# A change to a kernel

A Trainium2 kernel in raw Bass. Each change is traced through the code before it is run; then its result is given, and at the end why.

## The inputs

From the reference program:

~~~python
kernel_name = 'mk_seq_preln_d1_jaxref_r4_7b5705'
_drawn_inputs = setup_inputs
def setup_inputs(seed: int=0):
    np.random.seed(seed)
    _w = jnp.asarray
    def _L0_attn_setup():
        import jax, jax.numpy as jnp
        import numpy as np
        D_MODEL = 512
        N_HEADS = 32
        N_KV_HEADS = 8
        D_K = D_MODEL // N_HEADS
        REPS = N_HEADS // N_KV_HEADS
        B, S = (2, 512)
        key = jax.random.key(seed)
        ks = jax.random.split(key, 6)
        sd = 1.0 / np.sqrt(D_MODEL)
        return {'x': jax.random.normal(ks[0], (B, S, D_MODEL), jnp.float32), 'Wq': jax.random.normal(ks[1], (D_MODEL, N_HEADS * D_K), jnp.float32) * sd, 'bq': jnp.zeros((N_HEADS * D_K,), jnp.float32), 'Wk': jax.random.normal(ks[2], (D_MODEL, N_KV_HEADS * D_K), jnp.float32) * sd, 'bk': jnp.zeros((N_KV_HEADS * D_K,), jnp.float32), 'Wv': jax.random.normal(ks[3], (D_MODEL, N_KV_HEADS * D_K), jnp.float32) * sd, 'bv': jnp.zeros((N_KV_HEADS * D_K,), jnp.float32), 'Wo': jax.random.normal(ks[4], (N_HEADS * D_K, D_MODEL), jnp.float32) * sd, 'bo': jnp.zeros((D_MODEL,), jnp.float32)}
    _L0_attn_in = _L0_attn_setup()
    def _L0_ffn_setup():
        import jax, jax.numpy as jnp
        import numpy as np
        NUM_EXPERTS_PER_TOK = 2
        key = jax.random.key(seed)
        k1, k2, k3, k4 = jax.random.split(key, 4)
        B, S, D, O, E = (4, 512, 512, 512, 8)
        x = jax.random.normal(k1, (B, S, D), dtype=jnp.float32)
        gate_w = jax.random.normal(k2, (E, D), dtype=jnp.float32) * (1.0 / np.sqrt(D))
        expert_w = jax.random.normal(k3, (E, O, D), dtype=jnp.float32) * (1.0 / np.sqrt(D))
        expert_b = jax.random.normal(k4, (E, O), dtype=jnp.float32) * 0.01
        return {'x': x, 'gate_w': gate_w, 'expert_w': expert_w, 'expert_b': expert_b}
    _L0_ffn_in = _L0_ffn_setup()
    _d = {'L0_attn_x': _L0_attn_in['x'], 'L0_attn_Wq': _L0_attn_in['Wq'], 'L0_attn_bq': _L0_attn_in['bq'], 'L0_attn_Wk': _L0_attn_in['Wk'], 'L0_attn_bk': _L0_attn_in['bk'], 'L0_attn_Wv': _L0_attn_in['Wv'], 'L0_attn_bv': _L0_attn_in['bv'], 'L0_attn_Wo': _L0_attn_in['Wo'], 'L0_attn_bo': _L0_attn_in['bo'], 'L0_ffn_gate_w': _L0_ffn_in['gate_w'], 'L0_ffn_expert_w': _L0_ffn_in['expert_w'], 'L0_ffn_expert_b': _L0_ffn_in['expert_b']}
    _x0 = _d['L0_attn_x']
    _d['L0_attn_x'] = jax.random.normal(jax.random.fold_in(jax.random.key(seed), 1), (1, 2048, 512), dtype=_x0.dtype)
    del _x0
    return _d
def setup_inputs(seed=0):
    import zlib
    import numpy as np
    out = dict(_drawn_inputs(seed))
    spreads = {'L0_attn_bq': (0.0, 0.312),
     'L0_attn_bk': (0.0, 0.8),
     'L0_attn_bv': (0.0, 0.1),
     'L0_attn_bo': (0.0, 0.1)}
    factors = {'L0_ffn_expert_b': 8.0}
    for name, (base, spread) in spreads.items():
        noise = np.random.default_rng([zlib.crc32(name.encode()), seed]).standard_normal(out[name].shape)
        drawn = base * np.exp(spread * noise) if base else spread * noise
        out[name] = jnp.asarray(drawn.astype(out[name].dtype))
    for name, factor in factors.items():
        out[name] = (out[name] * factor).astype(out[name].dtype)
    return out
~~~

## The kernel

This version passes the check below. Parts that the changes do not touch are left out, as marked.

~~~python
from contextlib import ExitStack
import concourse.bass as bass
from concourse import mybir
ALU = mybir.AluOpType
ACT = mybir.ActivationFunctionType
AX = mybir.AxisListType
F32 = mybir.dt.float32
BF16 = mybir.dt.bfloat16
U32 = mybir.dt.uint32
F32R = mybir.dt.float32r
P = 128
EPS = 1e-5
def preln_attention_moe(nc, x, Wq, bq, Wk, bk, Wv, bv, Wo, bo, gate_w, expert_w, expert_b, out):
    _, T, D = x.shape
    E = gate_w.shape[1]
    KVD = Wk.shape[1]
    DK = 16
    G = KVD // DK
    REP = D // KVD
    KD = D // P
    CH = 512
    NC = T // CH
    TT = CH // P
    NKT = T // P
    NKC = T // CH
    N = G * NC
    SCALE = DK ** -0.5
    Q_PART = [0, 1, 2, 0, 1, 0]
    K_PART = [0, 0, 0, 1, 1, 2]
    NTERM = len(Q_PART)
    CROW = NTERM * DK
    SROW = CROW + 3
    SLOTS = 8
    LEAD = 2
    PRING = 16
    UNITS = NKT * REP
    MUNITS = REP * TT * NKC // 2
    q_parts = nc.dram_tensor("q_parts", [3, D, T], BF16).ap()
    k_parts = nc.dram_tensor("k_parts", [3, KVD, T], BF16).ap()
    heads_out = nc.dram_tensor("heads_out", [N + 1, P, TT * REP * DK], F32).ap()
    x_t = x.rearrange("a (n p) d -> p (a n) d", p=P)
    out_t = out.rearrange("a (n p) d -> p (a n) d", p=P)
    with ExitStack() as ctx:
        def sb(name, shape, dt=F32):
            return ctx.enter_context(nc.sbuf_tensor(name, shape, dt))
        def sem(name):
            return ctx.enter_context(nc.semaphore(name))
        bank = ctx.enter_context(nc.psum_tensor("bank", [P, 8, CH], F32))
        v_cur = sb("v_cur", [P, NKT, 2 * DK])
        wo_hi = sb("wo_hi", [P, KD, D], F32R)
        wg_sb = sb("wg_sb", [P, KD, E])
        wg_hi = sb("wg_hi", [P, KD, E], F32R)
        wg_lo = sb("wg_lo", [P, KD, E], F32R)
        be_sb = sb("be_sb", [P, D])
        ident = sb("ident", [P, P])
# ... lines 56 to 65 left out
        eps_sb = sb("eps_sb", [P, 1])
# ... lines 67 to 71 left out
        o_acc = sb("o_acc", [P, CH])
# ... lines 73 to 83 left out
        g_pad = sb("g_pad", [P, 2, P])
        g_padT = sb("g_padT", [P, 2, P])
        def in_turn(*turns):
            made = []
            for turn in turns:
                with ExitStack() as stack:
                    made.append([stack.enter_context(nc.sbuf_tensor(name, shape, dt)) for name, shape, dt in turn])
            return made
        with nc.sbuf_tensor("we_raw", [P, E, KD, D], F32) as we_raw:
            pass
        we_lo = sb("we_lo", [P, E, KD, D], F32R)
        with nc.sbuf_tensor("wo_raw", [P, KD, D], F32) as wo_raw:
            pass
        wo_lo = sb("wo_lo", [P, KD, D], F32R)
# ... lines 98 to 102 left out
        x2_all = sb("x2_all", [P, NKT, D])
        EA = 6
        we_hi_a = sb("we_hi_a", [P, EA, KD, D], F32R)
        (atT_hi, atT_lo, at), (we_hi_b, x2T_hi, x2T_lo) = in_turn(
            [("atT_hi", [P, KD, CH], F32R), ("atT_lo", [P, KD, CH], F32R), ("at", [P, TT, D], F32)],
            [("we_hi_b", [P, E - EA, KD, D], F32R), ("x2T_hi", [P, 2, KD, P], F32R), ("x2T_lo", [P, 2, KD, P], F32R)])
        def we_hi(e):
            return we_hi_a[:, e, :, :] if e < EA else we_hi_b[:, e - EA, :, :]
        x_all = arena_q[:, 0:8192].rearrange("p (n d) -> p n d", d=D)
# ... lines 112 to 123 left out
        probs = arena_p[:, :].rearrange("p (r s) -> p r s", r=PRING)
        x_dma = [sem(f"x_dma{c}") for c in range(NC)]
        x_ready = sem("x_ready")
        wa_dma = sem("wa_dma")
        wc_dma = sem("wc_dma")
        consts = sem("consts")
        pool_step = sem("pool_step")
        mv_ready = sem("mv_ready")
        std_ready = sem("std_ready")
        xn_ready = sem("xn_ready")
        t_full = sem("t_full")
        t_evac = sem("t_evac")
        proj_full = sem("proj_full")
# ... lines 137 to 147 left out
        s_full = sem("s_full")
        p_ready = sem("p_ready")
        pv_done = sem("pv_done")
        v_ready = sem("v_ready")
# ... lines 152 to 162 left out
        rec_ready = sem("rec_ready")
        onorm_ready = sem("onorm_ready")
        o_dma = sem("o_dma")
        at_dma = sem("at_dma")
        xr_dma = sem("xr_dma")
        xb_ready = sem("xb_ready")
        wo_split = sem("wo_split")
        we_split = sem("we_split")
        wlo_ready = sem("wlo_ready")
        elo_ready = sem("elo_ready")
        at_full = sem("at_full")
        at_hi = sem("at_hi")
# ... lines 175 to 197 left out
        YU = E + 1
        YR = 3
        block = ctx.enter_context(nc.Block())
        @block.gpsimd
        def _(pool):
            pool.memset(ident[:, :], 0.0).then_inc(pool_step, 1)
            pool.memset(g_pad[:, :, :], 0.0).then_inc(consts, 1)
            pool.memset(be_sb[:, :], 0.0).then_inc(pool_step, 1)
            pool.memset(eps_sb[:, :], EPS).then_inc(consts, 1)
            pool.memset(v_cur[:, :, DK:2 * DK], 1.0).then_inc(consts, 1)
            pool.memset(o_acc[:, :], 1.0).then_inc(consts, 1)
            pool.iota(iota_f[:, :], [[1, E]], base=0, channel_multiplier=0,
                      allow_small_or_imprecise_dtypes=True).then_inc(consts, 1)
            pool.wait_ge(pool_step, 2)
            pool.affine_select(out=ident[:, :], in_=ident[:, :], compare_op=ALU.not_equal, fill=1.0,
                               base=0, pattern=[[-1, P]], channel_multiplier=1).then_inc(consts, 1)
            pool.dma_start(wo_raw[:, :, :], Wo.rearrange("(k p) n -> p k n", p=P)).then_inc(wc_dma, 16)
            pool.dma_start(wg_sb[:, :, :], gate_w.rearrange("(k p) n -> p k n", p=P)).then_inc(wc_dma, 16)
            pool.dma_start(be_sb[0:E, :], expert_b).then_inc(wc_dma, 16)
            pool.dma_start(bo_sb[:, :], bo.partition_broadcast(P)).then_inc(wc_dma, 16)
            for e in range(E):
                pool.dma_start(we_raw[:, e, :, :],
                               expert_w[e].rearrange("(k p) n -> p k n", p=P)).then_inc(wc_dma, 16)
            pool.wait_ge(consts, 6)
            pool.memset(k_st[CROW:SROW, 0, :], 1.0).then_inc(ones_ready, 1)
            pool.wait_ge(parts_stored, 1 + 16 * 5 * NC)
            pool.wait_ge(ones_ready, 1)
            pool.memset(k_st[CROW:SROW, 1:G, :], 1.0).then_inc(ones_ready, 1)
            pool.wait_ge(ones_ready, 2)
            pool.wait_ge(v_evac, 1 + NC)
            with pool.Fori(0, G) as g:
                pool.wait_ge(pv_done, PRING // REP + NKT * NC * g)
                pool.tensor_copy(v_cur[:, :, 0:DK], v_all[:, :, bass.ds(g * DK, DK)]).then_inc(v_ready, 1)
            pool.wait_ge(wc_dma, 16 * (4 + E))
            with pool.Fori(0, NC) as c:
                pool.wait_ge(xr_dma, 16 * (c + 1))
                for t in range(TT):
                    tile = x2_all[:, bass.ds(c * TT + t, 1), :].squeeze(1)
                    pool.tensor_tensor(tile, tile, bo_sb[:, :], ALU.add).then_inc(xb_ready, 1)
        @block.sync
        def _(sp):
            for c in range(NC):
                sp.dma_start(x_all[:, c * TT:(c + 1) * TT, :], x_t[:, c * TT:(c + 1) * TT, :]).then_inc(x_dma[c], 16)
            for c in range(NC):
                sp.wait_ge(x_dma[c], 16)
                sp.sem_inc(x_ready, 1)
            def wait_first(s, value):
                sp.wait_ge(s, value)
                sp.sem_inc(sp_passed, 1)
            def store_parts(c, u):
                wait_first(parts_ready, 5 * c + u + 1)
                dst = k_parts if u == 0 else q_parts[:, (u - 1) * P:u * P, :]
                sp.dma_start(dst[:, :, bass.ds(c * CH, CH)].rearrange("a p s -> p a s"),
                             parts[:, u, :, :]).then_inc(parts_stored, 16)
# ... lines 252 to 254 left out
            def load_keys(groups, done):
                for t in range(NTERM):
                    src = k_parts[K_PART[t]].rearrange("(g d) s -> d g s", d=DK)
                    sp.dma_start(k_st[t * DK:(t + 1) * DK, groups, :], src[:, groups, :]).then_inc(done, 16)
            def load_queries(j):
                g, qc, slot = j // NC, j % NC, j % SLOTS
                for t in range(NTERM):
                    src = q_parts[Q_PART[t]].rearrange("(f d) s -> d f s", d=DK)
                    sp.dma_start(q_st[t * DK:(t + 1) * DK, bass.ds(slot, 1), :, :].squeeze(1),
                                 src[:, bass.ds(g * REP, REP), bass.ds(qc * CH, CH)]).then_inc(q_dma, 16)
                wait_first(q_dma, 16 * NTERM * (j + 1))
            def place_shift(j):
                wait_first(shift_ready, j + 1)
                for a in range(3):
                    dst = q_st[CROW + a:CROW + a + 1, bass.ds(j % SLOTS, 1), :, :].squeeze(1)
                    sp.dma_start(dst.rearrange("o h (t q) -> o (h t) q", t=TT),
                                 shift[:, a, :]).then_inc(shift_dma, 16)
                wait_first(shift_dma, 1 + 48 * (j + 1))
            def store_heads(i):
                wait_first(onorm_ready, 1 + i + 1)
                sp.dma_start(heads_out[bass.ds(i, 1)].squeeze(0),
                             o_norm[:, :, :, :].rearrange("p t h d -> p (t h d)")).then_inc(o_dma, 16)
            store_parts(NC - 1, 0)
            sp.wait_ge(parts_stored, 1 + 16 * (5 * (NC - 1) + 1))
            load_keys(slice(0, 1), k0_dma)
            for j in range(LEAD):
                load_queries(j)
            for u in range(1, 5):
                store_parts(NC - 1, u)
            sp.wait_ge(parts_stored, 1 + 16 * 5 * NC)
            load_keys(slice(1, G), kr_dma)
            with sp.Fori(LEAD, SLOTS) as j:
                load_queries(j)
            place_shift(0)
            with sp.Fori(0, N - SLOTS) as i:
                store_heads(i)
                place_shift(i + 1)
                wait_first(s_full, UNITS * (i + 1))
                load_queries(i + SLOTS)
            with sp.Fori(N - SLOTS, N - 1) as i:
                store_heads(i)
                place_shift(i + 1)
            with sp.Fori(N - 1, N + 1) as i:
                store_heads(i)
            sp.wait_ge(s_full, UNITS * N)
            with sp.Fori(0, NC) as c:
                sp.dma_start(x2_all[:, bass.ds(c * TT, TT), :], x_t[:, bass.ds(c * TT, TT), :]).then_inc(xr_dma, 16)
                wait_first(xr_dma, 16 * (c + 1))
            sp.wait_ge(o_dma, 1 + 16 * (N + 1))
            def load_heads(c):
                for g in range(G):
                    sp.dma_start(at[:, :, g * REP * DK:(g + 1) * REP * DK],
                                 heads_out[bass.ds(c + g * NC + 1, 1)].squeeze(0).rearrange(
                                     "p (t f) -> p t f", t=TT)).then_inc(at_dma, 16)
            load_heads(0)
            with sp.Fori(1, NC) as c:
                wait_first(at_full, TT * c)
                load_heads(c)
            with sp.Fori(0, NKT) as n:
                wait_first(y_done, YR + YU * (n + 1))
                sp.dma_start(out_t[:, bass.ds(n, 1), :], x2_all[:, bass.ds(n, 1), :]).then_inc(out_dma, 16)
            sp.wait_ge(out_dma, 16 * NKT)
        @block.scalar
        def _(act):
            for s, n in ((t_evac, 2), (proj_evac, 5), (p_ready, 2)):
                act.sem_inc(s, n)
            act.dma_start(wk_sb[:, :, :], Wk.rearrange("(k p) n -> p k n", p=P)).then_inc(wa_dma, 16)
            act.dma_start(wq_sb[:, :, :], Wq.rearrange("(k p) n -> p k n", p=P)).then_inc(wa_dma, 16)
            act.dma_start(wv_sb[:, :, :], Wv.rearrange("(k p) n -> p k n", p=P)).then_inc(wa_dma, 16)
            act.dma_start(bq_sb[:, :], bq).then_inc(wa_dma, 16)
            act.dma_start(bk_sb[:, :], bk).then_inc(wa_dma, 16)
            for t in range(TT):
                act.dma_start(bv_sb[:, t, :], bv.partition_broadcast(P)).then_inc(wa_dma, 16)
            act.wait_ge(consts, 6)
            def evacuate_transposes(n, dst, t):
                act.wait_ge(t_full, n + 1)
                act.activation(dst[:, :, t * P:(t + 1) * P],
                               bank[:, 6 + t % 2, :].rearrange("p (k s) -> p k s", k=KD),
                               ACT.Copy).then_inc(t_evac, 1)
            act.wait_ge(wa_dma, 16 * 9)
            def deviation(c):
                act.wait_ge(mv_ready, c + 1)
                act.activation(std[:, :], mv[:, :, 1], ACT.Sqrt, bias=eps_sb[:, 0:1]).then_inc(std_ready, 1)
            def project_chunk(c, last):
                for t in range(TT):
                    evacuate_transposes(c * TT + t, xT, t)
                if not last:
                    deviation(c + 1)
                act.wait_ge(parts_stored, 1 + 16 * 5 * c)
                for u in range(5):
                    act.wait_ge(proj_full, 5 * c + u + 1)
                    bias = bk_sb[:, 0:1] if u == 0 else bq_sb[:, u - 1:u]
                    act.activation(qf[:, u, :], bank[:, u, :], ACT.Identity, bias=bias).then_inc(proj_evac, 1)
                    act.wait_ge(proj_evac, 5 + 5 * c + u + 1)
                    act.activation(parts[:, u, 0, :], qf[:, u, :], ACT.Copy).then_inc(hi_ready, 1)
            deviation(0)
            with act.Fori(0, NC - 1) as c:
                project_chunk(c, False)
            project_chunk(NC - 1, True)
            act.activation(exp_warm[:, :], eps_sb[:, :], ACT.Exp)
            with act.Fori(0, N) as i:
                for u in range(UNITS):
                    act.wait_ge(s_full, UNITS * i + u + 1)
                    if u % REP == 0:
                        act.wait_ge(pv_done, NKT * i + u // REP + 1)
                    act.activation(probs[:, u % PRING, :], bank[:, u % 2, :],
                                   ACT.Exp, scale=SCALE).then_inc(p_ready, 1)
            def hi(dst, src):
                return act.activation(dst, src, ACT.Copy)
            act.wait_ge(wc_dma, 16 * (4 + E))
            hi(wo_hi[:, :, :], wo_raw[:, :, :]).then_inc(wo_split, 1)
            hi(wg_hi[:, :, :], wg_sb[:, :, :]).then_inc(wo_split, 1)
            act.wait_ge(pv_done, PRING // REP + NKT * N)
            for e in range(EA):
                hi(we_hi(e), we_raw[:, e, :, :]).then_inc(we_split, 1)
            with act.Fori(0, NC) as c:
                for t in range(TT):
                    act.wait_ge(at_full, TT * c + t + 1)
                    hi(atT_hi[:, :, t * P:(t + 1) * P],
                       bank[:, 6 + t % 2, :].rearrange("p (k s) -> p k s", k=KD)).then_inc(at_hi, 1)
            act.wait_ge(mv2_ready, NC)
            act.activation(std2[:, :], mv2[:, :, 1], ACT.Sqrt, bias=eps_sb[:, 0:1]).then_inc(std2_ready, 1)
            act.wait_ge(wo_full, NKT)
            for e in range(EA, E):
                hi(we_hi(e), we_raw[:, e, :, :]).then_inc(we_split, 1)
            def gate_tile(n, b):
                act.wait_ge(xt_full, n + 1)
                hi(x2T_hi[:, b, :, :], bank[:, 6, :].rearrange("p (k s) -> p k s", k=KD)).then_inc(xt_hi, 1)
                act.wait_ge(gd_ready, n + 1)
                act.activation(g_exp[:, b, 1:2], g_exp[:, b, 0:1], ACT.Exp).then_inc(ge_ready, 1)
                act.wait_ge(gT_full, n + 1)
                act.activation(g_padT[:, b, :], bank[:, 7, P:2 * P], ACT.Copy).then_inc(gT_evac, 1)
            with act.Fori(0, NKT // 2) as m:
                for b in range(2):
                    gate_tile(2 * m + b, b)
        @block.tensor
        def _(pe):
            pe.wait_ge(consts, 6)
            def transpose_tile(n, src, ready, t):
                pe.wait_ge(ready, n[0])
                pe.wait_ge(t_evac, n[1])
                for k in range(KD):
                    mm = pe.transpose(bank[:, 6 + t % 2, k * P:(k + 1) * P], src[:, t, k * P:(k + 1) * P], ident[:, :])
                mm.then_inc(t_full, 1)
            pe.wait_ge(wa_dma, 16 * 9)
            with pe.Fori(0, NC) as c:
                for t in range(TT):
                    transpose_tile((c * TT + t + 1, c * TT + t + 1), xn, xn_ready, t)
                pe.wait_ge(t_evac, 2 + TT * (c + 1))
                for u in range(5):
                    pe.wait_ge(proj_evac, 5 * c + u + 1)
                    for k in range(KD):
                        w = wk_sb[:, k, :] if u == 0 else wq_sb[:, k, (u - 1) * P:u * P]
                        mm = pe.matmul(bank[:, u, :], w, xT[:, k, :], start=(k == 0), stop=(k == KD - 1))
                    mm.then_inc(proj_full, 1)
                pe.wait_ge(v_evac, c + 1)
                for t in range(TT):
                    for k in range(KD):
                        mm = pe.matmul(bank[:, 5, t * KVD:(t + 1) * KVD], xT[:, k, t * P:(t + 1) * P],
                                       wv_sb[:, k, :], start=(k == 0), stop=(k == KD - 1))
                mm.then_inc(v_full, 1)
            def max_unit(j, m):
                h, qt, half = m // (2 * TT), m // 2 % TT, m % 2
                pe.wait_ge(m_done, MUNITS * j + m + 1)
                qo = (j % SLOTS) * (REP * CH) + h * CH + qt * P
                for q in range(2):
                    mm = pe.matmul(bank[:, 2 + 2 * (m % 2) + q, :], q_flat[0:CROW, bass.ds(qo, P)],
                                   k_flat[0:CROW, bass.ds((j // NC) * T + (2 * half + q) * CH, CH)],
                                   start=True, stop=True)
                mm.then_inc(m_full, 1)
            def max_transpose(j):
                pe.wait_ge(maxq_ready, j + 1)
                pe.transpose(bank[0:REP * TT, 7, 0:P], max_q[:, :], ident[:, :]).then_inc(mT_full, 1)
            def score_unit(i, u):
                kt, h = u // REP, u % REP
                pe.wait_ge(p_ready, UNITS * i + u + 1)
                qo = (i % SLOTS) * (REP * CH) + h * CH
                pe.matmul(bank[:, u % 2, :], k_flat[0:SROW, bass.ds((i // NC) * T + kt * P, P)],
                          q_flat[0:SROW, bass.ds(qo, CH)], start=True, stop=True).then_inc(s_full, 1)
            def value_product(i, kt):
                pe.wait_ge(p_ready, 2 + UNITS * i + REP * (kt + 1))
                for h in range(REP):
                    mm = pe.matmul(bank[32 * h:32 * h + 32, 6, :], v_cur[:, kt, :],
                                   probs[:, (REP * kt + h) % PRING, :],
                                   start=(kt == 0), stop=(kt == NKT - 1))
                mm.then_inc(pv_done, 1)
            def output_transpose(i):
                pe.wait_ge(o_ready, i + 1)
                pe.wait_ge(neg_ready, min(i, N - 1) + 2 if isinstance(i, int) else i + 2)
                for t in range(TT):
                    mm = pe.transpose(bank[:, 7, t * P:(t + 1) * P], o_acc[:, t * P:(t + 1) * P], ident[:, :])
                mm.then_inc(oT_full, 1)
# ... lines 447 to 458 left out
            def round_(i, with_max, with_shift):
                pe.wait_ge(shift_dma, 1 + 48 * (i + 1))
                if with_max:
                    pe.wait_ge(q_dma, 16 * NTERM * (i + LEAD + 1))
                pe.wait_ge(v_ready, i // NC + 1)
                for kt in range(NKT):
                    score_unit(i, REP * kt)
                    score_unit(i, REP * kt + 1)
                    if with_max:
                        max_unit(i + LEAD, 2 * kt)
                    if with_max and kt < NKT - 1:
                        max_unit(i + LEAD, 2 * kt + 1)
                    score_unit(i, REP * kt + 2)
                    score_unit(i, REP * kt + 3)
                    if with_max and kt == NKT - 1:
                        max_unit(i + LEAD, 2 * kt + 1)
                    if kt >= 1:
                        if kt == 1:
                            pe.wait_ge(o_ready, i + 1)
                        value_product(i, kt - 1)
                    if kt == 2:
                        output_transpose(i)
                    if kt == 5 and with_shift:
                        pe.wait_ge(onorm_ready, i + 2)
                        max_transpose(i + 1)
                value_product(i, NKT - 1)
# ... lines 485 to 488 left out
            output_transpose(N)
            def product(out_, lhs, rhs, first=True, last=True):
                terms = [(lhs[0], rhs[0]), (lhs[1], rhs[0]), (lhs[0], rhs[1])]
                for q, (a, w) in enumerate(terms):
                    for k in range(KD):
                        mm = pe.matmul(out_, a(k), w(k), start=(q == 0 and k == 0), stop=(q == 2 and k == KD - 1))
                return mm
            pe.wait_ge(m_done, 2 + MUNITS * N)
            pe.wait_ge(o_ready, 1 + N)
            pe.wait_ge(p_ready, 2 + UNITS * N)
            pe.wait_ge(wlo_ready, 2)
            with pe.Fori(0, NC) as c:
                pe.wait_ge(at_dma, 16 * G * (c + 1))
                for t in range(TT):
                    pe.wait_ge(at_evac, TT * c + t + 1)
                    for k in range(KD):
                        mm = pe.transpose(bank[:, 6 + t % 2, k * P:(k + 1) * P], at[:, t, k * P:(k + 1) * P], ident[:, :])
                    mm.then_inc(at_full, 1)
                for t in range(TT):
                    pe.wait_ge(at_evac, 2 + TT * c + t + 1)
                    pe.wait_ge(x2_ready, TT * c + t + 1)
                    product(bank[:, 4 + t % 2, :],
                            [lambda k: atT_hi[:, k, t * P:(t + 1) * P], lambda k: atT_lo[:, k, t * P:(t + 1) * P]],
                            [lambda k: wo_hi[:, k, :], lambda k: wo_lo[:, k, :]]).then_inc(wo_full, 1)
            def transpose_x(n, b):
                pe.wait_ge(xn2_ready, n + 1)
                for k in range(KD):
                    mm = pe.transpose(bank[:, 6, k * P:(k + 1) * P], xn2[:, b, k * P:(k + 1) * P], ident[:, :])
                mm.then_inc(xt_full, 1)
            def halves(b):
                return [lambda k: x2T_hi[:, b, k, :], lambda k: x2T_lo[:, b, k, :]]
            def gate_logits(n, b):
                pe.wait_ge(xt_evac, n + 1)
                product(bank[:, 7, 0:E], halves(b),
                        [lambda k: wg_hi[:, k, :], lambda k: wg_lo[:, k, :]]).then_inc(gl_full, 1)
            def transpose_gate(n, b):
                pe.wait_ge(gw_ready, n + 1)
                pe.transpose(bank[:, 7, P:2 * P], g_pad[:, b, :], ident[:, :]).then_inc(gT_full, 1)
            def expert(n, b, e):
                pe.wait_ge(y_done, YU * n + e + 1)
                product(bank[:, e % YR, :], halves(b),
                        [lambda k: we_hi(e)[:, k, :], lambda k: we_lo[:, e, k, :]]).then_inc(y_full, 1)
            def expert_tile(n, b, first, last):
                nb = 1 - b
                for e in range(E):
                    if e == 0 and not last:
                        transpose_x(n + 1, nb)
                    if e == 4 and not last:
                        gate_logits(n + 1, nb)
                    if e == 6 and not last:
                        transpose_gate(n + 1, nb)
                    if first:
                        pe.wait_ge(elo_ready, e + 1)
                    expert(n, b, e)
                pe.wait_ge(gT_evac, n + 1)
                pe.wait_ge(y_done, YU * n + E + 1)
                pe.matmul(bank[:, E % YR, :], g_padT[:, b, :], be_sb[:, :], start=True, stop=True).then_inc(y_full, 1)
            transpose_x(0, 0)
            gate_logits(0, 0)
            transpose_gate(0, 0)
            expert_tile(0, 0, True, False)
            expert_tile(1, 1, False, False)
            with pe.Fori(1, NKT // 2 - 1) as m:
                for b in range(2):
                    expert_tile(2 * m + b, b, False, False)
            expert_tile(NKT - 2, 0, False, False)
            expert_tile(NKT - 1, 1, False, True)
        @block.vector
        def _(dve):
            for s, n in ((v_evac, 1), (parts_stored, 1), (pv_done, PRING // REP), (m_done, 2), (neg_ready, 1),
                         (shift_dma, 1), (o_ready, 1), (onorm_ready, 1), (o_dma, 1), (x2_ready, 2),
                         (at_evac, 2), (y_done, YR)):
                dve.sem_inc(s, n)
            dve.wait_ge(consts, 6)
            def chain(s, base):
                n = [0]
                def link(ins):
                    n[0] += 1
                    ins.then_inc(s, 1)
                    dve.wait_ge(s, base + n[0])
                    dve.sem_inc(dve_passed, 1)
                return link
            STEPS_N, STEPS_S = TT * 2 + 1, 5 * 2
            def normalise_chunk(c):
                link = chain(step_n, STEPS_N * c)
                dve.wait_ge(x_ready, c + 1)
                for t in range(TT):
                    link(dve.bn_stats(stats[:, t, :], x_all[:, bass.ds(c * TT + t, 1), :].squeeze(1)))
                for t in range(TT):
                    link(dve.bn_aggr(mv[:, t, :], stats[:, t, :]))
                dve.sem_inc(mv_ready, 1)
                dve.wait_ge(std_ready, c + 1)
                link(dve.reciprocal(rstd[:, :], std[:, :]))
                if not isinstance(c, int):
                    dve.wait_ge(t_full, TT * c)
                for t in range(TT):
                    dve.tensor_scalar(xn[:, t, :], x_all[:, bass.ds(c * TT + t, 1), :].squeeze(1), mv[:, t, 0:1],
                                      rstd[:, t:t + 1], ALU.subtract, ALU.mult).then_inc(xn_ready, 1)
            def split_chunk(c):
                link = chain(step_s, STEPS_S * c)
                for u in range(5):
                    dve.wait_ge(hi_ready, 5 * c + u + 1)
                    link(dve.tensor_tensor(qf[:, u, :], qf[:, u, :], parts[:, u, 0, :], ALU.subtract))
                    link(dve.tensor_copy(parts[:, u, 1, :], qf[:, u, :]))
                    dve.tensor_tensor(parts[:, u, 2, :], qf[:, u, :], parts[:, u, 1, :],
                                      ALU.subtract).then_inc(parts_ready, 1)
                dve.wait_ge(v_full, c + 1)
                dve.tensor_tensor(v_all[:, bass.ds(c * TT, TT), :], bank[:, 5, :].rearrange("p (t n) -> p t n", t=TT),
                                  bv_sb[:, :, :], ALU.add).then_inc(v_evac, 1)
            normalise_chunk(0)
            with dve.Fori(0, NC - 1) as c:
                normalise_chunk(c + 1)
                split_chunk(c)
            split_chunk(NC - 1)
            def reduce_unit(j, m):
                dve.wait_ge(m_full, MUNITS * j + m + 1)
                dve.reduce_max(max_kc[:, m:m + 1], bank[:, 2 + 2 * (m % 2):4 + 2 * (m % 2), :].rearrange("p a s -> p (a s)"),
                               AX.X).then_inc(m_done, 1)
            def combine_max(j):
                dve.wait_ge(m_done, 2 + MUNITS * (j + 1))
                dve.reduce_max(max_q[:, :], max_kc[:, :].rearrange("p (r c) -> p r c", c=2),
                               AX.X).then_inc(maxq_ready, 1)
            def make_shift(j):
                link = chain(step_m, 3 * j)
                dve.wait_ge(mT_full, j + 1)
                dve.wait_ge(shift_dma, 1 + 48 * j)
                dve.tensor_scalar(negmax[:, :], bank[0:REP * TT, 7, 0:P], -1.0, None, ALU.mult).then_inc(neg_ready, 1)
                dve.wait_ge(neg_ready, 1 + j + 1)
                link(dve.tensor_copy(shift[:, 0, :], negmax[:, :]))
                link(dve.tensor_tensor(negmax[:, :], negmax[:, :], shift[:, 0, :], ALU.subtract))
                link(dve.tensor_copy(shift[:, 1, :], negmax[:, :]))
                dve.tensor_tensor(shift[:, 2, :], negmax[:, :], shift[:, 1, :], ALU.subtract).then_inc(shift_ready, 1)
            def normalise(i):
                dve.wait_ge(oT_full, i + 1)
                dve.wait_ge(o_dma, 1 + 16 * i)
                o = bank[:, 7, :].rearrange("p (t h f) -> p t h f", t=TT, h=REP)
                dve.reciprocal(o_rec[:, :, :, :], o[:, :, :, DK:DK + 1]).then_inc(rec_ready, 1)
                dve.wait_ge(rec_ready, i + 1)
                dve.tensor_tensor(o_norm[:, :, :, :], o[:, :, :, 0:DK], o_rec[:, :, :, :].to_broadcast([P, TT, REP, DK]),
                                  ALU.mult).then_inc(onorm_ready, 1)
# ... lines 629 to 635 left out
            def round_(i, with_max, with_shift):
                for kt in range(NKT):
                    if with_max:
                        for half in range(2):
                            reduce_unit(i + LEAD, 2 * kt + half)
                    if kt == 2:
                        normalise(i)
                    if kt == 5 and with_shift:
                        make_shift(i + 1)
                if with_max:
                    combine_max(i + LEAD)
                dve.wait_ge(pv_done, PRING // REP + NKT * (i + 1))
                dve.tensor_copy(o_acc[:, :], bank[:, 6, :]).then_inc(o_ready, 1)
                if with_max:
                    dve.wait_ge(maxq_ready, i + LEAD + 1)
            with dve.Fori(0, N - LEAD) as i:
                round_(i, True, True)
            round_(N - 2, False, True)
            round_(N - 1, False, False)
            normalise(N)
            dve.wait_ge(wo_split, 2)
            dve.tensor_tensor(wo_lo[:, :, :], wo_raw[:, :, :], wo_hi[:, :, :], ALU.subtract).then_inc(wlo_ready, 1)
            dve.tensor_tensor(wg_lo[:, :, :], wg_sb[:, :, :], wg_hi[:, :, :], ALU.subtract).then_inc(wlo_ready, 1)
            def expert_lo(e):
                dve.wait_ge(we_split, e + 1)
                dve.tensor_tensor(we_lo[:, e, :, :], we_raw[:, e, :, :], we_hi(e), ALU.subtract).then_inc(elo_ready, 1)
            for e in range(4):
                expert_lo(e)
            STEPS_C = TT * 2 + 1
            with dve.Fori(0, NC) as c:
                link = chain(step_c, STEPS_C * c)
                for t in range(TT):
                    dve.wait_ge(at_hi, TT * c + t + 1)
                    dst = atT_lo[:, :, t * P:(t + 1) * P]
                    dve.tensor_tensor(dst, bank[:, 6 + t % 2, :].rearrange("p (k s) -> p k s", k=KD),
                                      atT_hi[:, :, t * P:(t + 1) * P], ALU.subtract).then_inc(at_evac, 1)
                for t in range(TT):
                    tile = x2_all[:, bass.ds(c * TT + t, 1), :].squeeze(1)
                    dve.wait_ge(wo_full, TT * c + t + 1)
                    dve.wait_ge(xb_ready, TT * c + t + 1)
                    dve.tensor_tensor(tile, bank[:, 4 + t % 2, :], tile, ALU.add).then_inc(x2_ready, 1)
                    dve.wait_ge(x2_ready, 2 + TT * c + t + 1)
                    dve.sem_inc(dve_passed, 1)
                    link(dve.bn_stats(stats[:, t, :], tile))
                    link(dve.bn_aggr(mv[:, t, :], stats[:, t, :]))
                link(dve.tensor_copy(mv2[:, bass.ds(c * TT, TT), :], mv[:, :, :]))
                dve.sem_inc(mv2_ready, 1)
            dve.wait_ge(std2_ready, 1)
            dve.reciprocal(rstd2[:, :], std2[:, :]).then_inc(step_c, 1)
            dve.wait_ge(step_c, STEPS_C * NC + 1)
            def normalise_tile(n, b):
                dve.tensor_scalar(xn2[:, b, :], x2_all[:, bass.ds(n, 1), :].squeeze(1),
                                  mv2[:, bass.ds(n, 1), 0], rstd2[:, bass.ds(n, 1)],
                                  ALU.subtract, ALU.mult).then_inc(xn2_ready, 1)
                dve.wait_ge(xt_hi, n + 1)
                dve.tensor_tensor(x2T_lo[:, b, :, :], bank[:, 6, :].rearrange("p (k s) -> p k s", k=KD),
                                  x2T_hi[:, b, :, :], ALU.subtract).then_inc(xt_evac, 1)
            STEPS_G = 8
            def gate_top2(n, b):
                link = chain(step_g, STEPS_G * n)
                dve.wait_ge(gl_full, n + 1)
                link(dve.tensor_copy(logits[:, b, :], bank[:, 7, 0:E]))
                link(dve.max(top[:, b, :], logits[:, b, :]))
                link(dve.max_index(top_i[:, b, :], top[:, b, :], logits[:, b, :]))
                dve.tensor_tensor(g_exp[:, b, 0:1], top[:, b, 1:2], top[:, b, 0:1], ALU.subtract).then_inc(gd_ready, 1)
                link(dve.tensor_copy(top_f[:, b, :], top_i[:, b, 0:2]))
                return link
            def gate_weights(n, b, link):
# ... lines 704 to 709 left out
                link(dve.tensor_scalar(g_pad[:, b, 0:E], iota_f[:, :], top_f[:, b, 0:1], g_w[:, b, 0:1],
                                       ALU.is_equal, ALU.mult))
                dve.tensor_tensor(g_pad[:, b, 0:E], g_pad[:, b, 0:E], g_tmp[:, b, :], ALU.add).then_inc(gw_ready, 1)
            def add_expert(n, b, e):
                tile = x2_all[:, bass.ds(n, 1), :].squeeze(1)
                dve.wait_ge(y_full, YU * n + e + 1)
                dve.wait_ge(y_done, YR + YU * n + e)
                dve.scalar_tensor_tensor(tile, bank[:, e % YR, :], g_pad[:, b, e:e + 1], tile,
                                         ALU.mult, ALU.add).then_inc(y_done, 1)
            def expert_tile(n, b, first, last):
                nb = 1 - b
                dve.wait_ge(gw_ready, n + 1)
                if not last:
                    normalise_tile(n + 1, nb)
                for e in range(E):
                    if first and e < E - 4:
                        expert_lo(e + 4)
                    add_expert(n, b, e)
                    if e == 3 and not last:
                        link = gate_top2(n + 1, nb)
                    if e == 4 and not last:
                        gate_weights(n + 1, nb, link)
                tile = x2_all[:, bass.ds(n, 1), :].squeeze(1)
                dve.wait_ge(y_full, YU * n + E + 1)
                dve.wait_ge(y_done, YR + YU * n + E)
                dve.tensor_tensor(tile, bank[:, E % YR, :], tile, ALU.add).then_inc(y_done, 1)
            normalise_tile(0, 0)
            gate_weights(0, 0, gate_top2(0, 0))
# ... lines 738 to 744 left out
_INS = ["L0_attn_x", "L0_attn_Wq", "L0_attn_bq", "L0_attn_Wk", "L0_attn_bk", "L0_attn_Wv", "L0_attn_bv",
        "L0_attn_Wo", "L0_attn_bo", "L0_ffn_gate_w", "L0_ffn_expert_w", "L0_ffn_expert_b"]
def kernel(**inputs):
# ... lines 748 to 752 left out
    for name in _INS:
# ... lines 754 to 762 left out
        args.append(nc.dram_tensor(f"in_{name}", a.shape, mybir.dt.from_np(a.dtype), kind="ExternalInput").ap())
    out = nc.dram_tensor("out_y", arrays["in_L0_attn_x"].shape, F32, kind="ExternalOutput").ap()
# ... lines 765 to 768 left out
~~~

## The check

Each version is built for the chip and then run in the instruction-level simulator with its race detector on. The run must end, and the outputs must be finite and agree with the reference within bounds. A version can fail by a data race, a semaphore race, a deadlock, NaN or inf, wrong values, a read of memory that it has not written, or a refusal by the build. The simulator fills memory that was never written with NaN and refuses most reads of bytes that still belong to an earlier tile.

## Change 1, to the kernel above

~~~diff
--- before.py
+++ after.py
@@ -127,6 +127,8 @@
         wa_dma = sem("wa_dma")
         wc_dma = sem("wc_dma")
         consts = sem("consts")
+        ident_ready = sem("ident_ready")
+        iota_ready = sem("iota_ready")
         pool_step = sem("pool_step")
         mv_ready = sem("mv_ready")
         std_ready = sem("std_ready")
@@ -201,24 +203,21 @@
         @block.gpsimd
         def _(pool):
             pool.memset(ident[:, :], 0.0).then_inc(pool_step, 1)
-            pool.memset(g_pad[:, :, :], 0.0).then_inc(consts, 1)
-            pool.memset(be_sb[:, :], 0.0).then_inc(pool_step, 1)
-            pool.memset(eps_sb[:, :], EPS).then_inc(consts, 1)
-            pool.memset(v_cur[:, :, DK:2 * DK], 1.0).then_inc(consts, 1)
-            pool.memset(o_acc[:, :], 1.0).then_inc(consts, 1)
+            pool.wait_ge(pool_step, 1)
+            pool.affine_select(out=ident[:, :], in_=ident[:, :], compare_op=ALU.not_equal, fill=1.0,
+                               base=0, pattern=[[-1, P]], channel_multiplier=1).then_inc(ident_ready, 1)
             pool.iota(iota_f[:, :], [[1, E]], base=0, channel_multiplier=0,
-                      allow_small_or_imprecise_dtypes=True).then_inc(consts, 1)
-            pool.wait_ge(pool_step, 2)
-            pool.affine_select(out=ident[:, :], in_=ident[:, :], compare_op=ALU.not_equal, fill=1.0,
-                               base=0, pattern=[[-1, P]], channel_multiplier=1).then_inc(consts, 1)
+                      allow_small_or_imprecise_dtypes=True).then_inc(iota_ready, 1)
             pool.dma_start(wo_raw[:, :, :], Wo.rearrange("(k p) n -> p k n", p=P)).then_inc(wc_dma, 16)
             pool.dma_start(wg_sb[:, :, :], gate_w.rearrange("(k p) n -> p k n", p=P)).then_inc(wc_dma, 16)
+            pool.wait_ge(consts, 5)
             pool.dma_start(be_sb[0:E, :], expert_b).then_inc(wc_dma, 16)
             pool.dma_start(bo_sb[:, :], bo.partition_broadcast(P)).then_inc(wc_dma, 16)
             for e in range(E):
                 pool.dma_start(we_raw[:, e, :, :],
                                expert_w[e].rearrange("(k p) n -> p k n", p=P)).then_inc(wc_dma, 16)
-            pool.wait_ge(consts, 6)
+            pool.wait_ge(ident_ready, 1)
+            pool.wait_ge(iota_ready, 1)
             pool.memset(k_st[CROW:SROW, 0, :], 1.0).then_inc(ones_ready, 1)
             pool.wait_ge(parts_stored, 1 + 16 * 5 * NC)
             pool.wait_ge(ones_ready, 1)
@@ -229,10 +228,12 @@
                 pool.wait_ge(pv_done, PRING // REP + NKT * NC * g)
                 pool.tensor_copy(v_cur[:, :, 0:DK], v_all[:, :, bass.ds(g * DK, DK)]).then_inc(v_ready, 1)
             pool.wait_ge(wc_dma, 16 * (4 + E))
-            with pool.Fori(0, NC) as c:
+            pool.wait_ge(s_full, UNITS * N)
+            for c in range(NC):
+                pool.dma_start(x2_all[:, c * TT:(c + 1) * TT, :], x_t[:, c * TT:(c + 1) * TT, :]).then_inc(xr_dma, 16)
                 pool.wait_ge(xr_dma, 16 * (c + 1))
                 for t in range(TT):
-                    tile = x2_all[:, bass.ds(c * TT + t, 1), :].squeeze(1)
+                    tile = x2_all[:, c * TT + t, :]
                     pool.tensor_tensor(tile, tile, bo_sb[:, :], ALU.add).then_inc(xb_ready, 1)
         @block.sync
         def _(sp):
@@ -291,22 +292,22 @@
                 place_shift(i + 1)
                 wait_first(s_full, UNITS * (i + 1))
                 load_queries(i + SLOTS)
-            with sp.Fori(N - SLOTS, N - 1) as i:
+            with sp.Fori(N - SLOTS, N - 2) as i:
                 store_heads(i)
                 place_shift(i + 1)
-            with sp.Fori(N - 1, N + 1) as i:
-                store_heads(i)
-            sp.wait_ge(s_full, UNITS * N)
-            with sp.Fori(0, NC) as c:
-                sp.dma_start(x2_all[:, bass.ds(c * TT, TT), :], x_t[:, bass.ds(c * TT, TT), :]).then_inc(xr_dma, 16)
-                wait_first(xr_dma, 16 * (c + 1))
-            sp.wait_ge(o_dma, 1 + 16 * (N + 1))
             def load_heads(c):
                 for g in range(G):
                     sp.dma_start(at[:, :, g * REP * DK:(g + 1) * REP * DK],
-                                 heads_out[bass.ds(c + g * NC + 1, 1)].squeeze(0).rearrange(
+                                 heads_out[bass.ds(c + (g * NC + 1), 1)].squeeze(0).rearrange(
                                      "p (t f) -> p t f", t=TT)).then_inc(at_dma, 16)
+            sp.wait_ge(o_dma, 1 + 16 * (N - 2))
+            sp.wait_ge(v_ready, G)
             load_heads(0)
+            store_heads(N - 2)
+            place_shift(N - 1)
+            for i in (N - 1, N):
+                store_heads(i)
+            sp.wait_ge(o_dma, 1 + 16 * (N + 1))
             with sp.Fori(1, NC) as c:
                 wait_first(at_full, TT * c)
                 load_heads(c)
@@ -325,13 +326,12 @@
             act.dma_start(bk_sb[:, :], bk).then_inc(wa_dma, 16)
             for t in range(TT):
                 act.dma_start(bv_sb[:, t, :], bv.partition_broadcast(P)).then_inc(wa_dma, 16)
-            act.wait_ge(consts, 6)
+            act.wait_ge(consts, 1)
             def evacuate_transposes(n, dst, t):
                 act.wait_ge(t_full, n + 1)
                 act.activation(dst[:, :, t * P:(t + 1) * P],
                                bank[:, 6 + t % 2, :].rearrange("p (k s) -> p k s", k=KD),
                                ACT.Copy).then_inc(t_evac, 1)
-            act.wait_ge(wa_dma, 16 * 9)
             def deviation(c):
                 act.wait_ge(mv_ready, c + 1)
                 act.activation(std[:, :], mv[:, :, 1], ACT.Sqrt, bias=eps_sb[:, 0:1]).then_inc(std_ready, 1)
@@ -348,9 +348,13 @@
                     act.wait_ge(proj_evac, 5 + 5 * c + u + 1)
                     act.activation(parts[:, u, 0, :], qf[:, u, :], ACT.Copy).then_inc(hi_ready, 1)
             deviation(0)
+            act.wait_ge(wa_dma, 16 * 9)
             with act.Fori(0, NC - 1) as c:
                 project_chunk(c, False)
             project_chunk(NC - 1, True)
+            act.wait_ge(wc_dma, 16 * (4 + E))
+            act.activation(wo_hi[:, :, :], wo_raw[:, :, :], ACT.Copy).then_inc(wo_split, 1)
+            act.activation(wg_hi[:, :, :], wg_sb[:, :, :], ACT.Copy).then_inc(wo_split, 1)
             act.activation(exp_warm[:, :], eps_sb[:, :], ACT.Exp)
             with act.Fori(0, N) as i:
                 for u in range(UNITS):
@@ -361,17 +365,19 @@
                                    ACT.Exp, scale=SCALE).then_inc(p_ready, 1)
             def hi(dst, src):
                 return act.activation(dst, src, ACT.Copy)
-            act.wait_ge(wc_dma, 16 * (4 + E))
-            hi(wo_hi[:, :, :], wo_raw[:, :, :]).then_inc(wo_split, 1)
-            hi(wg_hi[:, :, :], wg_sb[:, :, :]).then_inc(wo_split, 1)
-            act.wait_ge(pv_done, PRING // REP + NKT * N)
-            for e in range(EA):
-                hi(we_hi(e), we_raw[:, e, :, :]).then_inc(we_split, 1)
-            with act.Fori(0, NC) as c:
+            def expert_hi(e, dst):
+                hi(dst, we_raw[:, bass.ds(e, 1), :, :].squeeze(1)).then_inc(we_split, 1)
+            def attention_hi(c):
                 for t in range(TT):
                     act.wait_ge(at_full, TT * c + t + 1)
                     hi(atT_hi[:, :, t * P:(t + 1) * P],
                        bank[:, 6 + t % 2, :].rearrange("p (k s) -> p k s", k=KD)).then_inc(at_hi, 1)
+            act.wait_ge(pv_done, PRING // REP + NKT * N)
+            with act.Fori(0, NC - 1) as c:
+                attention_hi(c)
+                for q in range(2):
+                    expert_hi(2 * c + q, we_hi_a[:, bass.ds(2 * c + q, 1), :, :].squeeze(1))
+            attention_hi(NC - 1)
             act.wait_ge(mv2_ready, NC)
             act.activation(std2[:, :], mv2[:, :, 1], ACT.Sqrt, bias=eps_sb[:, 0:1]).then_inc(std2_ready, 1)
             act.wait_ge(wo_full, NKT)
@@ -389,17 +395,18 @@
                     gate_tile(2 * m + b, b)
         @block.tensor
         def _(pe):
-            pe.wait_ge(consts, 6)
+            pe.wait_ge(ident_ready, 1)
+            pe.wait_ge(consts, 5)
             def transpose_tile(n, src, ready, t):
                 pe.wait_ge(ready, n[0])
                 pe.wait_ge(t_evac, n[1])
                 for k in range(KD):
                     mm = pe.transpose(bank[:, 6 + t % 2, k * P:(k + 1) * P], src[:, t, k * P:(k + 1) * P], ident[:, :])
                 mm.then_inc(t_full, 1)
-            pe.wait_ge(wa_dma, 16 * 9)
             with pe.Fori(0, NC) as c:
                 for t in range(TT):
                     transpose_tile((c * TT + t + 1, c * TT + t + 1), xn, xn_ready, t)
+                pe.wait_ge(wa_dma, 16 * 9)
                 pe.wait_ge(t_evac, 2 + TT * (c + 1))
                 for u in range(5):
                     pe.wait_ge(proj_evac, 5 * c + u + 1)
@@ -531,7 +538,9 @@
             def expert_tile(n, b, first, last):
                 nb = 1 - b
                 for e in range(E):
-                    if e == 0 and not last:
+                    if e == 1 and first:
+                        transpose_gate(0, 0)
+                    if e == (2 if first else 0) and not last:
                         transpose_x(n + 1, nb)
                     if e == 4 and not last:
                         gate_logits(n + 1, nb)
@@ -545,7 +554,6 @@
                 pe.matmul(bank[:, E % YR, :], g_padT[:, b, :], be_sb[:, :], start=True, stop=True).then_inc(y_full, 1)
             transpose_x(0, 0)
             gate_logits(0, 0)
-            transpose_gate(0, 0)
             expert_tile(0, 0, True, False)
             expert_tile(1, 1, False, False)
             with pe.Fori(1, NKT // 2 - 1) as m:
@@ -559,7 +567,11 @@
                          (shift_dma, 1), (o_ready, 1), (onorm_ready, 1), (o_dma, 1), (x2_ready, 2),
                          (at_evac, 2), (y_done, YR)):
                 dve.sem_inc(s, n)
-            dve.wait_ge(consts, 6)
+            dve.memset(eps_sb[:, :], EPS).then_inc(consts, 1)
+            dve.memset(o_acc[:, :], 1.0).then_inc(consts, 1)
+            dve.memset(v_cur[:, :, DK:2 * DK], 1.0).then_inc(consts, 1)
+            dve.memset(g_pad[:, :, :], 0.0).then_inc(consts, 1)
+            dve.memset(be_sb[:, :], 0.0).then_inc(consts, 1)
             def chain(s, base):
                 n = [0]
                 def link(ins):
@@ -600,6 +612,10 @@
                 normalise_chunk(c + 1)
                 split_chunk(c)
             split_chunk(NC - 1)
+            dve.wait_ge(wo_split, 2)
+            dve.tensor_tensor(wo_lo[:, :, :], wo_raw[:, :, :], wo_hi[:, :, :], ALU.subtract).then_inc(wlo_ready, 1)
+            dve.tensor_tensor(wg_lo[:, :, :], wg_sb[:, :, :], wg_hi[:, :, :], ALU.subtract).then_inc(wlo_ready, 1)
+            dve.wait_ge(iota_ready, 1)
             def reduce_unit(j, m):
                 dve.wait_ge(m_full, MUNITS * j + m + 1)
                 dve.reduce_max(max_kc[:, m:m + 1], bank[:, 2 + 2 * (m % 2):4 + 2 * (m % 2), :].rearrange("p a s -> p (a s)"),
@@ -653,14 +669,10 @@
             round_(N - 2, False, True)
             round_(N - 1, False, False)
             normalise(N)
-            dve.wait_ge(wo_split, 2)
-            dve.tensor_tensor(wo_lo[:, :, :], wo_raw[:, :, :], wo_hi[:, :, :], ALU.subtract).then_inc(wlo_ready, 1)
-            dve.tensor_tensor(wg_lo[:, :, :], wg_sb[:, :, :], wg_hi[:, :, :], ALU.subtract).then_inc(wlo_ready, 1)
-            def expert_lo(e):
+            def expert_lo(e, e_hi):
                 dve.wait_ge(we_split, e + 1)
-                dve.tensor_tensor(we_lo[:, e, :, :], we_raw[:, e, :, :], we_hi(e), ALU.subtract).then_inc(elo_ready, 1)
-            for e in range(4):
-                expert_lo(e)
+                dve.tensor_tensor(we_lo[:, bass.ds(e, 1), :, :].squeeze(1), we_raw[:, bass.ds(e, 1), :, :].squeeze(1), e_hi,
+                                  ALU.subtract).then_inc(elo_ready, 1)
             STEPS_C = TT * 2 + 1
             with dve.Fori(0, NC) as c:
                 link = chain(step_c, STEPS_C * c)
@@ -680,6 +692,7 @@
                     link(dve.bn_aggr(mv[:, t, :], stats[:, t, :]))
                 link(dve.tensor_copy(mv2[:, bass.ds(c * TT, TT), :], mv[:, :, :]))
                 dve.sem_inc(mv2_ready, 1)
+                expert_lo(c, we_hi_a[:, bass.ds(c, 1), :, :].squeeze(1))
             dve.wait_ge(std2_ready, 1)
             dve.reciprocal(rstd2[:, :], std2[:, :]).then_inc(step_c, 1)
             dve.wait_ge(step_c, STEPS_C * NC + 1)
@@ -723,7 +736,7 @@
                     normalise_tile(n + 1, nb)
                 for e in range(E):
                     if first and e < E - 4:
-                        expert_lo(e + 4)
+                        expert_lo(e + 4, we_hi(e + 4))
                     add_expert(n, b, e)
                     if e == 3 and not last:
                         link = gate_top2(n + 1, nb)
~~~

### Trace

1. Hunks in order.
- New semaphores `ident_ready`, `iota_ready`.
- Pool prologue: `ident` is built first, and `iota_f` signals `iota_ready`. Five memsets leave Pool. `consts` 5 is waited before the `be_sb` load.
- Pool tail: waits `s_full`, loads `x2_all` itself in a Python loop, adds `bo_sb`.
- SP: the stores of N-2, N-1, N and the shift of N-1 are unrolled. `load_heads(0)` moves before `store_heads(N - 2)`, behind `o_dma` and `v_ready`.
- ACT: `consts` 1, `wa_dma` wait after `deviation(0)`, `wo_hi`/`wg_hi` before attention, expert halves interleaved with `attention_hi`.
- PE: waits `ident_ready` and `consts` 5, `wa_dma` wait inside the loop, first gate transpose at e=1, `transpose_x(1)` at e=2.
- DVE: the five memsets, `wo_lo`/`wg_lo` and an `iota_ready` wait before attention, `expert_lo(c)` in the chunk loop, the dynamic-index `expert_lo`.

2. Constants: T=2048, D=512, KVD=128, G=8, REP=4, NC=4, TT=4, NKT=16, N=32, UNITS=64, E=8, EA=6.

3. `consts` now has five increments, all from DVE in order: eps, o_acc, v_cur, g_pad, be_sb. Is value 1 enough for ACT? Its only constant is `eps_sb`, and that memset is first on a queue the Trainium skill calls strict FIFO, each increment tied to its own instruction's completion. Sufficient. PE waits 5 before reading `o_acc`, `v_cur` and `be_sb`.

4. DVE no longer waits `consts`. Does its later `g_pad` write have an order after the memset? PE waits 5, transposes, increments `t_full`; ACT evacuates and increments `hi_ready`; DVE waits `hi_ready` in `split_chunk`. A semaphore path exists. The `o_acc` write follows `pv_done` from PE in the same way.

5. `be_sb`: Pool's DMA overwrites rows 0..7 after `pool.wait_ge(consts, 5)`, so the memset has landed. PE reads it after `gT_evac`, from ACT, which waited `wc_dma` 16*12. Increments to `wc_dma`: wo, wg, be, bo, eight experts = 12. The total matches.

6. `ident`: memset, `wait_ge(pool_step, 1)`, select. `pool_step` now has that one increment. PE is the only reader and waits `ident_ready`. `iota_f` is read by DVE after `dve.wait_ge(iota_ready, 1)`.

7. Does any start-up wait form a cycle? Pool waits `consts` 5, which DVE raises with no prior wait. PE transposes need `xn`, which needs `std`, which needs `eps_sb` and `mv_ready`. PE waits `wa_dma` 144 before the first projection, ACT before its first bias. Nine DMAs (3+2+4) give 144. No cycle.

8. Early wo split. ACT reads `wo_raw` after `wc_dma` 192; DVE writes `wo_lo`, whose allocation follows the closed `wo_raw` and so reuses its bytes, after `wait_ge(wo_split, 2)`. The operation is elementwise in place at equal dtype width, as it was. Does DVE waiting there stall ACT? ACT has already passed `project_chunk(NC - 1)`, whose needs from DVE (`xn_ready`, `parts_ready` through SP for chunk 2) precede the DVE wait. `wo_hi` and `wg_hi` are standing allocations outside the arenas. Closed.

9. SP tail. The loop runs i=24..29, so rows 0..29 of `heads_out` are issued. `o_dma` 1+16*30 = 481 is one DVE increment plus 30 complete DMAs, and no other DMA on that semaphore is in flight. `load_heads(0)` reads rows g*4+1 = 1,5,...,29. Row 29 is the last and is covered. Rows 30, 31 and 32 are stored afterwards, and the wait 1+16*33 precedes c=1, which reads up to 30; c=3 reads 4,8,...,32. Good.

10. Can SP be stuck before `place_shift(31)`? `v_ready` 8 needs Pool's g=7 copy, which waits `pv_done` 4+64*7 = 452, reached after round 27. `o_dma` 481 needs `normalise(29)`, in round 29. Both arrive without shift 31. `place_shift(30)` ran at i=29, so round 30 proceeds. `max_transpose(31)` in round 30 needs `onorm_ready` 32, from `normalise(30)`, which waits `o_dma` 481, no SP step after the load. No deadlock.

11. What bytes does `at` cover while the last rounds still run? The arena definitions are left out. By sizes, `x2_all` is 32 KiB, `we_hi_a` 48, `atT_hi` and `atT_lo` 8 each, so `at` starts at 96 KiB of the reused region. `q_st` in bf16 is 32 KiB, `k_st` 32 and, if fp32 as `v_cur`, `probs` 32: together 96. The next 8 KiB fits `v_all` (16*128*4). `sp.wait_ge(v_ready, G)` is exactly the last read of `v_all`. The fit is consistent, not proven by printed lines.

12. Pool's `x2_all` load now waits only `s_full` 2048, where SP had also passed the final `onorm_ready`. If `x2_all` lies on `arena_q` (the same first 32 KiB), its late readers are score and max matmuls. Max units end in round 29, and PE completes matmuls in order, so 2048 covers both. DMA writes of shift 31 were waited by PE through `shift_dma`. `probs` lies in `arena_p`, still read by the last value products, and by the sizes above is not beneath `x2_all`.

13. Pool chunk loop: DMA c, wait 16*(c+1), four adds, `xb_ready`. One DMA is in flight on `xr_dma`. DVE waits `xb_ready` before using each tile; `bo_sb` is covered by `wc_dma`.

14. ACT interleave. c=0: experts 0,1; c=1: 2,3; c=2: 4,5; EA=6 is filled, `we_split` 6. It starts after `pv_done` 4+512, so the probability buffer is finished. DVE `expert_lo(c)` needs `we_split` 1,2,3,4 for c=0..3, available after ACT chunks 0,0,1,1. ACT's `attention_hi(c)` needs only `at_evac` steps DVE has done earlier in that chunk. No cycle. `we_lo[e]` overwrites `we_raw[e]` after its high half was taken.

15. Does `atT_hi` for c+1 overwrite operands in use? ACT waits `at_full` for the new tile, issued on PE after chunk c's products, and matmuls complete in program order. `we_hi_b` still waits `wo_full` 16.

16. First expert tile. PE: `gate_logits(0)`, expert 0 with `elo_ready` 1 and `y_done` 1 (preset 3), gate transpose, expert 1, `transpose_x(1)`. DVE enters `normalise_tile(1, 1)` and waits `xt_hi` 2 before any `add_expert`. Does PE reach `transpose_x(1)` without an add? Experts 0 and 1 need `y_done` 1 and 2, below 3, and low halves 0..3 already exist. Had it stood past expert 3 it would hang; at e=2 it does not. ACT `gate_tile(0)` gets `gT_full` 1 at e=1, then serves tile 1.

17. Banks there: experts use 0..2, cleared by the `m_done` and `p_ready` waits. Bank 7 is written by the gate transpose after `gw_ready`, following DVE's logits read. `gate_logits(1)` needs `xt_evac` 2, which follows ACT's tile-0 bank 7 read on its FIFO queue. Bank 6 is rewritten after `xn2_ready` 2, behind DVE's earlier read. Closed.

18. Operand legality: dynamic slices with `squeeze(1)` are whole [P,4,512] blocks inside their tensors. DVE memsets are SBUF fp32. No SBUF growth, two semaphores more. The partly omitted `gate_weights` and `kernel` are not altered.

19. No fault found. The riskiest new access is the early write of `at`, closed by `sp.wait_ge(v_ready, G)` if it lies on `v_all`; next is the earlier `x2_all` load, closed by `pool.wait_ge(s_full, UNITS * N)`. The residual doubt is the unprinted arena layout. The forecast is a pass.

Verdict before the run: it passes the check (chance of passing: 82 in 100).

### Result

The version failed with a data race.

~~~text
PsumBankConflict: PSUM bank conflict (core 0): DVE READ(bank) and the earlier PE WRITE(bank) both use PSUM bank 7, partitions 0-31, and nothing orders them: the earlier instruction is PE instruction #6524 and engine DVE is only synchronized with PE instructions through #6516.
Prior Instruction I-2719 :  PE Matmult out=[dt.float32@bank_set+3968:[[4096, 128], [1, 128]]] in=[dt.float32@ident_set:[[128, 128], [1, 128]], dt.float32@at_set+896:[[2048, 128], [1, 128]]] start_tensor_calc=True stop_tensor_calc=True is_transpose=True tile_size=(128, 128) tile_position=(0, 0)  update:S[at_full]++1
Current Instruction I-4271 : DVE Reciprocal wait:S[o_dma]>=513 out=[dt.float32@o_rec_set:[[16, 128], [1, 16]]] in=[dt.float32@bank_set+3600:[[4096, 128], [32, 16]]]  update:S[rec_ready]++1
~~~

## Trying a fix

The current instruction is the `dve.reciprocal` of `normalise(N)`: its wait `S[o_dma]>=513` is 1 + 16*32. The prior one is a PE transpose of `at` for t=1, k=3: 3968 = 7*512 + 384, in bank 7, updating `at_full`. PE #6524 is eight transposes past #6516, the last one DVE has seen, so it closes t=1 of chunk 0. Before the change, `wlo_ready` 2 came after `normalise(N)` on DVE, and `load_heads(0)` came after all 33 stores, so PE was held twice. The change moved both early; `o_ready` 1+N precedes `output_transpose(N)`'s reader. Step 17 checked only the later bank-7 use. PE needs the completion of DVE's last bank-7 read: `onorm_ready` N+2, one preset plus N+1 normalisations. Waiting on PE keeps the early load and split. Bank 6 is covered by `o_ready`, banks 2 to 5 by `m_done`.

~~~diff
--- before.py
+++ after.py
@@ -503,4 +503,5 @@
             pe.wait_ge(m_done, 2 + MUNITS * N)
             pe.wait_ge(o_ready, 1 + N)
+            pe.wait_ge(onorm_ready, 2 + N)
             pe.wait_ge(p_ready, 2 + UNITS * N)
             pe.wait_ge(wlo_ready, 2)
~~~

The multiply that raises `onorm_ready` to 34 follows the reciprocal through `rec_ready`, so both bank-7 reads finish before PE transposes `at`. The total is 1 + 33 = 34, so the wait is reachable. `normalise(N)` needs `oT_full` 33, already issued by PE, and `o_dma` 513 from SP's stores, which need nothing later from PE, so no cycle appears. The remaining risk is a fault after this point, mainly in the unprinted arena layout beneath `at` and `x2_all`. Chance of passing: 85 in 100.

The patched version passed the check.

The run confirms that `onorm_ready` 2 + N orders `normalise(N)`'s reads before the new transposes; the patched version was not run on a chip. The patch cures the fault and keeps the early loads and splits. It gives up the overlap of chunk 0's first transpose, into bank 6, with `normalise(N)`: only t=1 needs the wait, so it could stand before that tile instead.

## Why change 1 failed

The deciding rule is that PE may write a PSUM bank in a 32-partition quadrant only once the DVE accesses of that bank and quadrant that come before the write have completed, whatever brings PE to the write. Here both instructions cover all 128 partitions of bank 7. Before the change no wait on PE named that read. The order came by way of `at_dma` and `wlo_ready`, both signalled only after it.

The fault is real on a chip too: the Trainium skill's PSUM page says TensorE and VectorE in one bank and quadrant at once raise an error, and PE may also overwrite the results before they are read.

The trace in hindsight. Step 9 went wrong by omission. It checked only which `heads_out` rows the early `load_heads(0)` reads, and did not ask what else the old `o_dma` wait ordered through `at_dma`. Step 8 checked the bytes of the early `wo_lo` but not PE's `pe.wait_ge(wlo_ready, 2)`, the second order lost. Step 17 covered banks only in the expert tile, so no step visited `bank[:, 6 + t % 2, k * P:(k + 1) * P]` for c=0, t=1.

Listing PE's waits between `output_transpose(N)` and that write shows it: `at_evac` 2 is met by the preset, and none of the others follows DVE's last bank 7 reads, in `normalise(N)`.

Step 19 therefore ranked SBUF placement as the main risk, although the overlap it needed to test was a PSUM one. Step 14 says too little where it has `attention_hi(c)` need only `at_evac` steps of its own chunk: for c of 1 or more its first two tiles rest on `at_evac` steps of the chunk before, and `at_full` also follows that chunk's products with their `x2_ready` waits; for every c `at_full` follows `at_dma`. DVE raises what these need before `expert_lo(c)`, so the absence of a cycle still holds. The counts in steps 9, 10 and 14, such as `v_ready` 8, `o_dma` 481 and `we_split` 6, hold on recount.

To carry over. When a load or a producer is moved ahead of a phase boundary, list every consumer wait it feeds, and recheck each PSUM bank and each other buffer that the consumer touches next against the earlier accesses that the old, later signal had ordered before it.
